# A change to a kernel

A Trainium2 kernel in raw Bass. Each change is traced through the code before it is run; then its result is given, and at the end why.

## The inputs

The reference program's inputs, by name, type and shape:

~~~text
x: float32 [4, 512, 128, 64]
L0_conv_ln_attn_g: float32 [8192]
L0_conv_ln_attn_b: float32 [8192]
L0_conv_ln_freq_g: float32 [8192]
L0_conv_ln_freq_b: float32 [8192]
L0_conv_ln_time_g: float32 [8192]
L0_conv_ln_time_b: float32 [8192]
L0_conv_Wk: float32 [8192, 64]
L0_conv_Wv: float32 [8192, 64]
L0_conv_Wr: float32 [8192, 64]
L0_conv_Wo: float32 [64, 8192]
L0_conv_w_decay: float32 [64]
L0_conv_freq_W: float32 [64, 64, 3]
L0_conv_freq_b: float32 [64]
L0_conv_time_W: float32 [8192, 1, 3]
L0_conv_time_b: float32 [8192]
L0_conv_time_ln_g: float32 [8192]
L0_conv_time_ln_b: float32 [8192]
L0_conv_ffn_W1: float32 [64, 256]
L0_conv_ffn_b1: float32 [256]
L0_conv_ffn_W2: float32 [256, 64]
L0_conv_ffn_b2: float32 [64]
L1_conv_ln_attn_g: float32 [8192]
L1_conv_ln_attn_b: float32 [8192]
L1_conv_ln_freq_g: float32 [8192]
L1_conv_ln_freq_b: float32 [8192]
L1_conv_ln_time_g: float32 [8192]
L1_conv_ln_time_b: float32 [8192]
L1_conv_Wk: float32 [8192, 64]
L1_conv_Wv: float32 [8192, 64]
L1_conv_Wr: float32 [8192, 64]
L1_conv_Wo: float32 [64, 8192]
L1_conv_w_decay: float32 [64]
L1_conv_freq_W: float32 [64, 64, 3]
L1_conv_freq_b: float32 [64]
L1_conv_time_W: float32 [8192, 1, 3]
L1_conv_time_b: float32 [8192]
L1_conv_time_ln_g: float32 [8192]
L1_conv_time_ln_b: float32 [8192]
L1_conv_ffn_W1: float32 [64, 256]
L1_conv_ffn_b1: float32 [256]
L1_conv_ffn_W2: float32 [256, 64]
L1_conv_ffn_b2: float32 [64]
~~~

## The kernel

This version passes the check below.

~~~python
import concourse.bass as bass
from concourse import mybir
from contextlib import ExitStack
F32 = mybir.dt.float32
F32R = mybir.dt.float32r
ALU = mybir.AluOpType
ACT = mybir.ActivationFunctionType
P = 128
LAYERS = 2
BATCH, TIME, FREQ, HID = 4, 512, 128, 64
D = FREQ * HID
STATE = 64
CH = D // P
T = 128
TPB = TIME // T
TILES = BATCH * TPB
GC = 8
NG = CH // GC
HC = GC // 2
NH = CH // HC
NU = 2 * NH
QC = 16
NQ = CH // QC
ZS = NG + 1
EPS = 1e-5
LN_PER_TILE = 4
LN_PER_LAYER = 2 + TILES * LN_PER_TILE
PREP = 17
CHAIN_B = 25
CHAIN_BATCH = 1 + TPB * (51 + CHAIN_B)
CHAIN_LAYER = CHAIN_B + BATCH * CHAIN_BATCH
(G2, B2, G4, B4) = range(4)
(B1, G1, ONE, G3, B3, TB, W0, W1, W2) = range(9)
def build(nc, x_in, out, weights):
    x_mid = nc.dram_tensor("x_mid_dram", [TILES, P, CH, T], F32).ap()
    sources, targets = [x_in, x_mid], [x_mid, out]
    with ExitStack() as ctx:
        def sb(name, shape, dtype=F32):
            return ctx.enter_context(nc.sbuf_tensor(name, shape, dtype))
        def ps(name, shape):
            return ctx.enter_context(nc.psum_tensor(name, shape, F32))
        def sem(name):
            return ctx.enter_context(nc.semaphore(name))
        xt = sb("xt", [P, CH, T + 1])
        xa = [sb(f"xa{i}", [P, QC, T + 1]) for i in range(2)]
        to = sb("to", [P, CH + 2, T + 1])
        w_proj = sb("w_proj", [P, CH, 4 * STATE])
        w_out = sb("w_out", [P, CH // 2, P])
        z = sb("z", [P, 2, GC, T])
        mid = sb("mid", [P, 2, 2, HC * T])
        vec = sb("vec", [P, 4, CH])
        tap = sb("tap", [P, 4, CH])
        head0 = sb("head0", [P, CH, 2])
        head = sb("head", [P, CH, 2])
        w_up = sb("w_up", [P, 4 * HID])
        w_up_hi = sb("w_up_hi", [P, 4 * HID], F32R)
        w_up_lo = sb("w_up_lo", [P, 4 * HID], F32R)
        x3_parts = [[sb(f"x3_parts{i}{par}", [P, HC * T], F32R) for par in range(2)] for i in range(2)]
        w_down = sb("w_down", [P, 2, HID])
        w_main = sb("w_main", [P, P])
        w_edge = sb("w_edge", [P, HID])
        cols = sb("cols", [P, 8])
        ident = sb("ident", [P, P])
        ones = sb("ones", [P, P])
        diag = sb("diag", [P, 2 * T])
        rows = sb("rows", [P, 2 * T])
        rows_b = sb("rows_b", [P, 3 * T])
        stat = sb("stat", [P, 16])
        proj_const = sb("proj_const", [P, 4])
        wo_sum = sb("wo_sum", [P, 1])
        gram_wo = sb("gram_wo", [STATE, 2 * STATE])
        carry = sb("carry", [STATE, 1])
        sr = sb("sr", [P, 2 * T])
        kv = sb("kv", [P, T])
        states = sb("states", [STATE, T])
        wox = sb("wox", [P, T])
        rr = wox[0:STATE, :]
        vlow = diag[0:STATE, 0:T]
        ulast = rows_b[:, 2 * T:3 * T].rearrange("p (c i) -> p c i", i=2)
        fo = mid[:, 0, :, :]
        vecp = z[:, 0, 0:HC + 1, :].rearrange("p a (b c) -> p (a b) c", c=CH)
        pa = ps("pa", [P, 512])
        pg = ps("pg", [P, 512])
        pf = ps("pf", [P, 2, 2, 512])
        py = ps("py", [P, 2, 512])
        attn_ps, conv_ps = pf[:, 0], pf[:, 1]
        tap_ps = pf.rearrange("p s a (c t) -> p s (a c) t", t=T)
        xt_loaded = [sem(f"xt_loaded{q}") for q in range(NQ)]
        xa_loaded = [sem(f"xa_loaded{i}") for i in range(2)]
        stored = [sem(f"stored{q}") for q in range(NQ)]
        w_loaded = sem("w_loaded")
        ones_set = sem("ones_set")
        w_proj_loaded = [sem(f"w_proj_loaded{q}") for q in range(NQ)]
        consts_set = sem("consts_set")
        zeros_set = sem("zeros_set")
        prep_vec = sem("prep_vec")
        prep_act = sem("prep_act")
        prep_mm = sem("prep_mm")
        proj_done = sem("proj_done")
        var_ready = sem("var_ready")
        rstd_ready = sem("rstd_ready")
        diag_ready = sem("diag_ready")
        rows_done = sem("rows_done")
        gate_in = sem("gate_in")
        gate_done = sem("gate_done")
        sr_ready = sem("sr_ready")
        gsr_done = sem("gsr_done")
        quad_ready = sem("quad_ready")
        sums_done = sem("sums_done")
        head_used = sem("head_used")
        u_saved = sem("u_saved")
        chain = sem("chain")
        attn_done = sem("attn_done")
        x1_done = sem("x1_done")
        z_ready = sem("z_ready")
        z_used = sem("z_used")
        conv_done = sem("conv_done")
        fo_done = sem("fo_done")
        x2_done = sem("x2_done")
        gram_done = sem("gram_done")
        to_done = sem("to_done")
        x3_done = sem("x3_done")
        high_done = sem("high_done")
        low_done = sem("low_done")
        up_done = sem("up_done")
        mid_done = sem("mid_done")
        down_done = sem("down_done")
        x4_done = sem("x4_done")
        block = ctx.enter_context(nc.Block())
        N_W_LOADS = 14
        def tile_loop(eng, body):
            with eng.Fori(0, BATCH) as b:
                for k in range(TPB):
                    body(k, b * TPB + k, b)
        @block.sync
        def _(sp):
            def piece(tensor, n, q):
                if isinstance(n, int):
                    return tensor[n, :, q * QC:(q + 1) * QC, :]
                n, ahead = n
                return tensor[ahead:TILES][bass.ds(n, 1), :, q * QC:(q + 1) * QC, :].rearrange("o p c t -> p (o c) t")
            def load_xa(source, n, q, run):
                if not (isinstance(run, int) and run * NQ + q < 2):
                    sp.wait_ge(proj_done, run * NQ + (q - 1))
                sp.dma_start(xa[q % 2][:, :, 0:T], piece(source, n, q)).then_inc(xa_loaded[q % 2], 16)
            def load_xt(source, n, q):
                sp.dma_start(xt[:, q * QC:(q + 1) * QC, 0:T], piece(source, n, q)).then_inc(xt_loaded[q], 16)
            def tile(source, target, layer, n, own, for_xt, after, after2=None):
                it, run = layer * TILES + n, layer * (TILES + 1) + n
                load_xa(source, after, 2, run + 1)
                load_xa(source, after, 3, run + 1)
                if after2 is not None:
                    load_xa(source, after2, 0, run + 2)
                    load_xa(source, after2, 1, run + 2)
                for q in range(NQ):
                    sp.wait_ge(x4_done, it * NH + (q + 1) * (QC // HC))
                    sp.dma_start(piece(target, own, q), xt[:, q * QC:(q + 1) * QC, 0:T]).then_inc(stored[q], 16)
                    if after2 is not None:
                        sp.wait_ge(stored[q], (it + 1) * 16)
                        load_xt(source, for_xt, q)
            for layer in range(LAYERS):
                w = weights[layer]
                if layer:
                    for q in range(NQ):
                        sp.wait_ge(stored[q], layer * TILES * 16)
                    sp.wait_ge(proj_done, layer * (TILES + 1) * NQ)
                    sp.wait_ge(diag_ready, layer * LN_PER_LAYER)
                n = 0
                for dst, src in [
                    (vec[:, :, :], w["vecs"][:, 0:4]), (vecp[:, 0:ONE], w["vecs"][:, 4:6]), (vecp[:, ONE + 1:W2 + 1], w["vecs"][:, 6:12]), (cols[:, :], w["cols"]),
                    (w_main[0:HID, 0:HID], w["freq_w"][1]), (w_main[HID:P, HID:P], w["freq_w"][1]),
                    (w_main[HID:P, 0:HID], w["freq_w"][2]), (w_main[0:HID, HID:P], w["freq_w"][0]),
                    (w_edge[HID:P, :], w["freq_w"][0]), (w_edge[0:HID, :], w["freq_w"][2]),
                    (w_up[0:HID, :], w["ffn_w1"]), (w_up[HID:P, :], w["ffn_w1"]),
                    (w_down[:, :, :], w["ffn_w2"].rearrange("(k p) n -> p k n", p=P)),
                    (w_out[:, :, :], w["w_out"]),
                ]:
                    sp.dma_start(dst, src).then_inc(w_loaded, 16)
                    n += 1
                assert n == N_W_LOADS
                for q in range(NQ):
                    sp.dma_start(w_proj[:, q * QC:(q + 1) * QC, :],
                                 w["w_proj"][:, q * QC:(q + 1) * QC, :]).then_inc(w_proj_loaded[q], 16)
                source, target, run = sources[layer], targets[layer], layer * (TILES + 1)
                for q in range(2):
                    load_xa(source, 0, q, run)
                for q in range(NQ):
                    load_xt(source, 0, q)
                for q in range(2, NQ):
                    load_xa(source, 0, q, run)
                for q in range(2):
                    load_xa(source, 1, q, run + 1)
                with sp.Fori(0, TILES - 2) as n:
                    tile(source, target, layer, n, (n, 0), (n, 1), (n + 1, 0), (n + 2, 0))
                tile(source, target, layer, TILES - 2, TILES - 2, TILES - 1, TILES - 1, 0)
                tile(source, target, layer, TILES - 1, TILES - 1, None, 0)
            for q in range(NQ):
                sp.wait_ge(stored[q], LAYERS * TILES * 16)
        @block.gpsimd
        def _(pool):
            nc.gpsimd.memset(ident[:, :], 0.0).then_inc(consts_set, 1)
            nc.gpsimd.memset(ones[:, :], 1.0).then_inc(consts_set, 1)
            nc.gpsimd.memset(stat[:, 15:16], -0.5).then_inc(consts_set, 1)
            nc.gpsimd.memset(to[:, 0, 0:T], 0.0).then_inc(consts_set, 1)
            nc.gpsimd.memset(to[:, CH + 1, 0:T], 0.0).then_inc(consts_set, 1)
            nc.gpsimd.memset(to[:, :, T:T + 1], 1.0).then_inc(consts_set, 1)
            nc.gpsimd.memset(xt[:, :, T:T + 1], 1.0).then_inc(consts_set, 1)
            nc.gpsimd.memset(xa[0][:, :, T:T + 1], 1.0).then_inc(consts_set, 1)
            nc.gpsimd.memset(xa[1][:, :, T:T + 1], 1.0).then_inc(consts_set, 1)
            pool.wait_ge(consts_set, 1)
            nc.gpsimd.affine_select(out=ident[:, :], in_=ident[:, :], compare_op=ALU.not_equal, fill=1.0,
                                    base=0, pattern=[[-1, P]], channel_multiplier=1).then_inc(consts_set, 1)
            with pool.Fori(0, LAYERS) as layer:
                def rstd(number):
                    pool.wait_ge(var_ready, number)
                    nc.gpsimd.tensor_tensor(stat[:, 6:7], stat[:, 5:6], stat[:, 15:16], ALU.pow).then_inc(rstd_ready, 1)
                for ln in range(2):
                    rstd(layer * LN_PER_LAYER + (ln + 1))
                with pool.Fori(0, TILES) as n:
                    for ln in range(LN_PER_TILE):
                        rstd(layer * LN_PER_LAYER + n * LN_PER_TILE + (2 + ln + 1))
        N_CONSTS = 10
        @block.scalar
        def _(act):
            def halves(s):
                return [(0, HC, 1), (HC, GC, 2)] if s == 0 else [(0, GC, s + 2)]
            def affine(dst, it, phase, s, scale, bias, also=None):
                for i0, i1, count in halves(s):
                    act.wait_ge(z_ready, (it * 3 + phase) * ZS + count)
                    for i in range(i0, i1):
                        c = GC * s + i
                        last = nc.scalar.activation(dst(i), z[:, s % 2, i, :], ACT.Identity,
                                                    bias=bias[:, c:c + 1], scale=scale[:, c:c + 1])
                        if also is not None:
                            last = also(i)
                    last.then_inc(z_used, 1)
            with act.Fori(0, LAYERS) as layer:
                act.wait_ge(w_loaded, (layer + 1) * (N_W_LOADS * 16))
                nc.scalar.activation(cols[0:STATE, 5:6], cols[0:STATE, 4:5], ACT.Exp).then_inc(prep_act, 1)
                act.wait_ge(prep_act, layer * 2 + 1)
                nc.scalar.activation(cols[0:STATE, 6:7], cols[0:STATE, 5:6], ACT.Exp, scale=-1.0).then_inc(prep_act, 1)
                def gate(ib):
                    act.wait_ge(gate_in, ib + 1)
                    nc.scalar.activation(rr, rr, ACT.Tanh, scale=0.5).then_inc(gate_done, 1)
                gate(layer * (TILES + 1))
                def tile(k, n, b):
                    it = layer * TILES + n
                    for s in range(NG + 2):
                        if s < NG:
                            affine(lambda i: to[:, 1 + GC * s + i, 0:T], it, 0, s, vec[:, G2], vec[:, B2])
                        for j in (2 * s - 3, 2 * s - 2):
                            if 0 <= j < NH:
                                act.wait_ge(conv_done, it * NH + (j + 1))
                                if j >= 2:
                                    act.wait_ge(x2_done, it * NH + (j - 1))
                                nc.scalar.activation(fo[:, j % 2, :], conv_ps[:, j % 2, :], ACT.Gelu_apprx_tanh,
                                                     bias=cols[:, 0:1]).then_inc(fo_done, 1)
                    for s in range(NG):
                        if s >= 2:
                            act.wait_ge(to_done, it * NG + (s - 1))
                        affine(lambda i: to[:, 1 + GC * s + i, 0:T], it, 1, s, tap[:, 2], tap[:, 3],
                               lambda i: nc.scalar.activation(tap_ps[:, s % 2, i, 1:T], z[:, s % 2, i, 0:T - 1],
                                                              ACT.Identity, scale=tap[:, 1, GC * s + i:GC * s + i + 1]))
                    def high(j):
                        act.wait_ge(x3_done, it * ZS + (1 if j == 0 else j // 2 + 2))
                        if j >= 2:
                            act.wait_ge(up_done, it * NU + (2 * j - 2))
                        for par in range(2):
                            own = slice(HID * par, HID * (par + 1))
                            nc.scalar.activation(x3_parts[j % 2][par][own, :].rearrange("p (c t) -> p c t", t=T),
                                                 xt[own, HC * j:HC * (j + 1), 0:T], ACT.Identity).then_inc(high_done, 1)
                    for s in range(NG + 2):
                        if s < NG:
                            affine(lambda i: z[:, s % 2, i, :], it, 2, s, vec[:, G4], vec[:, B4])
                        if s == 0:
                            high(0)
                            high(1)
                        if s >= 2:
                            for u in range(4 * (s - 2), 4 * (s - 1)):
                                act.wait_ge(up_done, it * NU + (u + 1))
                                if u >= 2:
                                    act.wait_ge(down_done, it * NU + (u - 1))
                                nc.scalar.activation(mid[:, u % 2], pf[:, u % 2], ACT.Gelu_apprx_tanh,
                                                     bias=cols[:, 1 + u % 2:2 + u % 2]).then_inc(mid_done, 1)
                                if u % 2 == 0 and u // 2 + 2 < NH:
                                    high(u // 2 + 2)
                        if s == 4:
                            gate(layer * (TILES + 1) + n + 1)
                tile_loop(act, tile)
        @block.vector
        def _(dve):
            v = nc.vector
            B_STEPS = (1, 5, 7, 8, 10, 12, 14)
            v.memset(sr[:, :], 0.0).then_inc(zeros_set, 1)
            dve.wait_ge(zeros_set, 1)
            dve.wait_ge(consts_set, N_CONSTS)
            with dve.Fori(0, LAYERS) as layer:
                step = [0]
                def prep(ins):
                    step[0] += 1
                    ins.then_inc(prep_vec, 1)
                    if step[0] < PREP:
                        dve.wait_ge(prep_vec, layer * PREP + step[0])
                v.memset(vecp[:, ONE], 1.0).then_inc(ones_set, 1)
                dve.wait_ge(prep_act, layer * 2 + 2)
                dve.wait_ge(prep_mm, layer * 2 + 1)
                prep(v.tensor_tensor(w_proj[:, :, 0:3 * STATE], w_proj[:, :, 0:3 * STATE],
                                     vecp[:, G1].unsqueeze(2).to_broadcast([P, CH, 3 * STATE]), ALU.mult))
                sums = pg[:, 0:8].rearrange("p (m i) -> p i m", i=4)
                prep(v.tensor_copy(proj_const[:, 0:2], sums[:, 0]))
                prep(v.tensor_scalar(proj_const[:, 2:4], sums[:, 1], -1.0, None, ALU.mult))
                prep(v.tensor_copy(wo_sum[STATE:P, :], pg[STATE:P, 4 + 2:4 + 3]))
                dve.wait_ge(prep_mm, layer * 2 + 2)
                for m in range(2):
                    prep(v.tensor_copy(gram_wo[:, m * STATE:(m + 1) * STATE], pf[0:STATE, 0, 0, 0:STATE]))
                prep(v.tensor_copy(w_up_hi[:, :], w_up[:, :]))
                prep(v.tensor_tensor(w_up_lo[:, :], w_up[:, :], w_up_hi[:, :].bitcast(F32), ALU.subtract))
                for k in range(3):
                    prep(v.tensor_tensor(tap[:, k], vecp[:, G3], vecp[:, W0 + k], ALU.mult))
                prep(v.tensor_tensor(tap[:, 3], vecp[:, W0], vecp[:, W1], ALU.add))
                prep(v.scalar_tensor_tensor(out=head0[:, :, 0], in0=tap[:, 3], scalar=-1.0, in1=vecp[:, B3],
                                            op0=ALU.mult, op1=ALU.mult))
                prep(v.scalar_tensor_tensor(out=head0[:, :, 1], in0=vecp[:, W0], scalar=-1.0, in1=vecp[:, B3],
                                            op0=ALU.mult, op1=ALU.mult))
                prep(v.tensor_tensor(tap[:, 3], tap[:, 3], vecp[:, W2], ALU.add))
                prep(v.tensor_tensor(tap[:, 3], tap[:, 3], vecp[:, B3], ALU.mult))
                prep(v.tensor_tensor(tap[:, 3], tap[:, 3], vecp[:, TB], ALU.add))
                assert step[0] == PREP
                MEAN, SQ, NVAR, VAR, RSTD = 0, 1, 4, 5, 6
                def chain_from(start, n_chain):
                    def link(ins, wait=True):
                        n_chain[0] += 1
                        ins.then_inc(chain, 1)
                        if wait:
                            dve.wait_ge(chain, start + n_chain[0])
                    return link
                def gram_stats(link, bank, at):
                    link(v.scalar_tensor_tensor(out=bank[:, at:at + T], in0=bank[:, at:at + T], scalar=1.0 / D,
                                                in1=ident[:, :], op0=ALU.mult, op1=ALU.mult,
                                                accum_out=stat[:, SQ:SQ + 1]))
                    link(v.tensor_scalar(stat[:, MEAN:MEAN + 1], bank[:, at + T:at + T + 1], 1.0 / D, None, ALU.mult))
                def stats_to_diag(link, ln):
                    link(v.scalar_tensor_tensor(out=stat[:, NVAR:NVAR + 1], in0=stat[:, MEAN:MEAN + 1],
                                                scalar=stat[:, MEAN:MEAN + 1], in1=stat[:, SQ:SQ + 1],
                                                op0=ALU.mult, op1=ALU.subtract))
                    link(v.tensor_scalar(stat[:, NVAR:NVAR + 1], stat[:, NVAR:NVAR + 1], -1.0, 0.0, ALU.mult, ALU.max))
                    v.tensor_scalar(stat[:, VAR:VAR + 1], stat[:, NVAR:NVAR + 1], EPS, None,
                                    ALU.add).then_inc(var_ready, 1)
                    link(v.tensor_scalar(diag[:, T:2 * T], ident[:, :], stat[:, MEAN:MEAN + 1], None, ALU.mult))
                    dve.wait_ge(rstd_ready, ln + 1)
                    v.tensor_scalar(diag[:, 0:T], ident[:, :], stat[:, RSTD:RSTD + 1], None,
                                    ALU.mult).then_inc(diag_ready, 1)
                def take_rows(link, ln, dst, wait=True):
                    dve.wait_ge(rows_done, ln + 1)
                    link(v.tensor_copy(dst, pg[:, 2 * T:4 * T]), wait)
                def b_segments(link, ib, ln, first):
                    def stats_of_x():
                        dve.wait_ge(proj_done, (ib + 1) * NQ)
                        gram_stats(link, pa, 2 * T)
                        stats_to_diag(link, ln)
                    def gate_input():
                        take_rows(link, ln, rows_b[:, 0:2 * T])
                        mean_rstd = rows_b[:, 2 * T:3 * T]
                        link(v.tensor_tensor(mean_rstd, rows_b[:, 0:T], rows_b[:, T:2 * T], ALU.mult))
                        link(v.tensor_tensor(rr, pa[0:STATE, T:2 * T], rows_b[0:STATE, 0:T], ALU.mult))
                        link(v.scalar_tensor_tensor(out=rr, in0=mean_rstd[0:STATE, :],
                                                    scalar=proj_const[0:STATE, 3:4], in1=rr,
                                                    op0=ALU.mult, op1=ALU.add))
                        v.tensor_scalar(rr, rr, proj_const[0:STATE, 1:2], None, ALU.add).then_inc(gate_in, 1)
                    def scan():
                        mean_rstd = rows_b[:, 2 * T:3 * T]
                        link(v.tensor_tensor(kv[:, :], pa[:, 0:T], rows_b[:, 0:T], ALU.mult))
                        link(v.scalar_tensor_tensor(out=kv[:, :], in0=mean_rstd, scalar=proj_const[:, 2:3],
                                                    in1=kv[:, :], op0=ALU.mult, op1=ALU.add))
                        link(v.tensor_scalar(kv[:, :], kv[:, :], proj_const[:, 0:1], None, ALU.add))
                        link(v.tensor_copy(vlow, kv[STATE:P, :]))
                        link(v.tensor_tensor(vlow, kv[0:STATE, :], vlow, ALU.mult))
                        if first:
                            link(v.memset(carry[:, :], 0.0))
                        else:
                            link(v.tensor_copy(carry[:, :], states[:, T - 1:T]))
                        link(v.tensor_tensor_scan(states[:, :], cols[0:STATE, 6:7].to_broadcast([STATE, T]),
                                                  vlow, carry[:, 0:1], ALU.mult, ALU.add))
                        link(v.tensor_scalar(wox[STATE:P, :], pa[STATE:P, T:2 * T], 2.0, None, ALU.mult))
                    def gated_state():
                        dve.wait_ge(gate_done, ib + 1)
                        link(v.tensor_scalar(rr, rr, 0.5, 0.5, ALU.mult, ALU.add))
                        v.tensor_tensor(sr[0:STATE, 0:T], rr, states[:, :], ALU.mult).then_inc(sr_ready, 1)
                        v.tensor_tensor(sr[STATE:P, T:2 * T], rr, states[:, :], ALU.mult).then_inc(sr_ready, 1)
                    def quadratic():
                        dve.wait_ge(gsr_done, ib + 1)
                        link(v.tensor_tensor(wox[STATE:P, :], pg[STATE:P, 0:T], wox[STATE:P, :], ALU.add))
                        v.tensor_tensor(wox[STATE:P, :], wox[STATE:P, :], sr[STATE:P, T:2 * T],
                                        ALU.mult).then_inc(quad_ready, 1)
                    def stats_of_x1():
                        dve.wait_ge(sums_done, ib + 1)
                        for at in range(2):
                            link(v.scalar_tensor_tensor(out=stat[:, at:at + 1], in0=pg[:, T + at:T + at + 1],
                                                        scalar=1.0 / D, in1=stat[:, at:at + 1],
                                                        op0=ALU.mult, op1=ALU.add))
                        stats_to_diag(link, ln + 1)
                    def rows_of_x1():
                        take_rows(link, ln + 1, rows_b[:, 0:2 * T], False)
                    return [stats_of_x, gate_input, scan, gated_state, quadratic, stats_of_x1, rows_of_x1]
                dve.wait_ge(prep_vec, (layer + 1) * PREP)
                steps = [0]
                for segment in b_segments(chain_from(layer * CHAIN_LAYER, steps), layer * (TILES + 1),
                                          layer * LN_PER_LAYER, True):
                    segment()
                assert steps[0] == CHAIN_B, steps[0]
                batch_steps = [0]
                def tile(k, n, b):
                    it = layer * TILES + n
                    x = xt
                    ln = layer * LN_PER_LAYER + n * LN_PER_TILE + 2
                    if k == 0:
                        batch_steps[0] = 0
                    link = chain_from(layer * CHAIN_LAYER + b * CHAIN_BATCH + CHAIN_B, batch_steps)
                    dve.wait_ge(chain, layer * CHAIN_LAYER + b * CHAIN_BATCH + CHAIN_B + batch_steps[0])
                    if k == 0:
                        link(v.tensor_copy(head[:, :, :], head0[:, :, :]))
                    def zs(phase, s):
                        return (it * 3 + phase) * ZS + (s + 2)
                    def normalise(src, c0, s, r):
                        for i0, i1 in ((0, HC), (HC, GC)) if s == 0 else ((0, GC),):
                            mean, rstd = (r[:, at * T:(at + 1) * T].unsqueeze(1).to_broadcast([P, i1 - i0, T])
                                          for at in (1, 0))
                            link(v.tensor_tensor(z[:, s % 2, i0:i1], src[:, c0 + i0:c0 + i1, 0:T], mean, ALU.subtract))
                            v.tensor_tensor(z[:, s % 2, i0:i1], z[:, s % 2, i0:i1], rstd, ALU.mult).then_inc(z_ready, 1)
                    for s in range(NG + 3):
                        if s < NG:
                            xg = x[:, GC * s:GC * (s + 1), 0:T]
                            if GC * s % QC == 0:
                                dve.wait_ge(xt_loaded[GC * s // QC], (it + 1) * 16)
                            dve.wait_ge(attn_done, it * NG + (s + 1))
                            v.tensor_tensor(xg, xg, attn_ps.rearrange("p a (c t) -> p (a c) t", t=T),
                                            ALU.add).then_inc(x1_done, 1)
                            dve.wait_ge(x1_done, it * NG + (s + 1))
                            if s >= 2:
                                dve.wait_ge(z_used, zs(0, s - 2))
                            normalise(x, GC * s, s, rows_b)
                        for j in (2 * (s - 1) - 3, 2 * (s - 1) - 2):
                            if 0 <= j < NH:
                                dve.wait_ge(fo_done, it * NH + (j + 1))
                                xh = x[:, HC * j:HC * (j + 1), 0:T]
                                v.tensor_tensor(xh, xh, fo[:, j % 2].rearrange("p (c t) -> p c t", t=T),
                                                ALU.add).then_inc(x2_done, 1)
                    dve.wait_ge(gram_done, it * 2 + 1)
                    gram_stats(link, pg, 0)
                    stats_to_diag(link, ln)
                    take_rows(link, ln, rows[:, :])
                    for s in range(NG + 1):
                        if s < NG:
                            dve.wait_ge(z_used, zs(1, s - 2) if s >= 2 else zs(0, NG - 2 + s))
                            if s >= 2:
                                dve.wait_ge(to_done, it * NG + (s - 1))
                            normalise(x, GC * s, s, rows)
                        if s >= 1:
                            g = s - 1
                            dve.wait_ge(z_ready, zs(1, g))
                            dve.wait_ge(z_used, zs(1, g))
                            cs = slice(GC * g, GC * (g + 1))
                            v.tensor_copy(ulast[:, cs, :], z[:, g % 2, :, T - 2:T]).then_inc(u_saved, 1)
                            tg = to[:, 1 + GC * g:1 + GC * (g + 1), :]
                            link(v.tensor_tensor(tg[:, :, 1:T], tg[:, :, 1:T], tap_ps[:, g % 2, :, 1:T], ALU.add))
                            v.tensor_tensor(tg[:, :, 0:2], tg[:, :, 0:2], head[:, cs, :], ALU.add).then_inc(head_used, 1)
                            for i in range(GC):
                                c = GC * g + i
                                last = v.scalar_tensor_tensor(
                                    out=tg[:, i, 2:T], in0=z[:, g % 2, i, 0:T - 2], scalar=tap[:, 0, c:c + 1],
                                    in1=tg[:, i, 2:T], op0=ALU.mult, op1=ALU.add)
                            last.then_inc(to_done, 1)
                    dve.wait_ge(u_saved, it * NG + NG)
                    dve.wait_ge(head_used, it * NG + NG)
                    link(v.tensor_tensor(head[:, :, 0], ulast[:, :, 0], tap[:, 0], ALU.mult))
                    link(v.tensor_tensor(head[:, :, 1], ulast[:, :, 1], tap[:, 1], ALU.mult))
                    link(v.tensor_tensor(head[:, :, 0], head[:, :, 0], head[:, :, 1], ALU.add))
                    link(v.tensor_tensor(head[:, :, 1], ulast[:, :, 1], tap[:, 0], ALU.mult))
                    dve.wait_ge(gram_done, it * 2 + 2)
                    gram_stats(link, pg, 0)
                    stats_to_diag(link, ln + 1)
                    take_rows(link, ln + 1, rows[:, :])
                    b_next = b_segments(link, layer * (TILES + 1) + n + 1, ln + 2, k == TPB - 1)
                    def ffn_residual(j):
                        dve.wait_ge(down_done, it * NU + (2 * j + 2))
                        xh = x[:, HC * j:HC * (j + 1), 0:T]
                        v.scalar_tensor_tensor(out=xh, in0=py[:, j % 2].rearrange("p (c t) -> p c t", t=T),
                                               scalar=cols[:, 3:4], in1=xh, op0=ALU.add, op1=ALU.add).then_inc(x4_done, 1)
                    def add_time_conv(s):
                        for i0, i1, count in ((0, HC, 1), (HC, GC, 2)) if s == 0 else ((0, GC, s + 2),):
                            dve.wait_ge(z_used, (it * 3 + 2) * ZS + count)
                            xg = x[:, GC * s + i0:GC * s + i1, 0:T]
                            v.tensor_tensor(xg, xg, z[:, s % 2, i0:i1], ALU.add).then_inc(x3_done, 1)
                    def split(j):
                        for par in range(2):
                            own, other = (slice(HID * p, HID * (p + 1)) for p in (par, 1 - par))
                            part = x3_parts[j % 2][par]
                            dve.wait_ge(high_done, it * (2 * NH) + (2 * j + par + 1))
                            v.tensor_tensor(part[other, :].rearrange("p (c t) -> p c t", t=T),
                                            x[own, HC * j:HC * (j + 1), 0:T],
                                            part[own, :].bitcast(F32).rearrange("p (c t) -> p c t", t=T),
                                            ALU.subtract).then_inc(low_done, 1)
                    normalise(to, 1, 0, rows)
                    add_time_conv(0)
                    for t in range(NH + 3):
                        if t < NH:
                            split(t)
                        if t == 0:
                            normalise(to, 1 + GC, 1, rows)
                        if t >= 3:
                            ffn_residual(t - 3)
                        if t % 2 == 0 and t // 2 + 2 < NG:
                            dve.wait_ge(x3_done, it * ZS + (t // 2 + 2))
                            normalise(to, 1 + GC * (t // 2 + 2), t // 2 + 2, rows)
                        if t % 2 == 1 and t // 2 + 1 < NG:
                            add_time_conv(t // 2 + 1)
                        if t in B_STEPS:
                            b_next[B_STEPS.index(t)]()
                    assert k < TPB - 1 or batch_steps[0] == CHAIN_BATCH, batch_steps[0]
                tile_loop(dve, tile)
        @block.tensor
        def _(pe):
            mm = nc.tensor.matmul
            A_FIRST = 7
            A_HELD = (44, 47)
            B_GROUPS = (0, 3, 4, 5)
            def gram(bank, at, x, c, first, last, **more):
                return mm(bank[:, at:at + T + 1], x[:, c, 0:T], x[:, c, :], start=first, stop=last, **more)
            def project(run, chunks):
                for c in chunks:
                    q, i = c // QC, c % QC
                    x = xa[q % 2]
                    if i == 0:
                        pe.wait_ge(xa_loaded[q % 2], (run * (NQ // 2) + (q // 2 + 1)) * 16)
                    stop = c == CH - 1
                    mm(pa[:, 0:T], w_proj[:, c, 0:P], x[:, i, 0:T], start=c == 0, stop=stop, skip_group_check=True)
                    mm(pa[:, T:2 * T], w_proj[:, c, P:2 * P], x[:, i, 0:T], start=False, stop=stop, skip_group_check=True)
                    last = gram(pa, 2 * T, x, i, False, stop, skip_group_check=True)
                    if i == QC - 1:
                        last.then_inc(proj_done, 1)
            def broadcast_rows(ln):
                pe.wait_ge(diag_ready, ln + 1)
                mm(pg[:, 2 * T:4 * T], ones[:, :], diag[:, :], start=True, stop=True).then_inc(rows_done, 1)
            def b_segments(ib, ln):
                def gram_times_state():
                    pe.wait_ge(sr_ready, ib * 2 + 2)
                    mm(pg[:, 0:T], gram_wo[:, :], sr[0:STATE, 0:T], start=True, stop=True).then_inc(gsr_done, 1)
                def sums():
                    pe.wait_ge(quad_ready, ib + 1)
                    mm(pg[:, T:T + 1], sr[STATE:P, T:2 * T], wo_sum[STATE:P, :], start=True, stop=True)
                    mm(pg[:, T + 1:T + 2], wox[STATE:P, :], ones[STATE:P, 0:1], start=True,
                       stop=True).then_inc(sums_done, 1)
                return [lambda: broadcast_rows(ln), gram_times_state, sums, lambda: broadcast_rows(ln + 1)]
            pe.wait_ge(consts_set, N_CONSTS)
            pe.wait_ge(zeros_set, 1)
            with pe.Fori(0, LAYERS) as layer:
                pe.wait_ge(w_loaded, (layer + 1) * (N_W_LOADS * 16))
                pe.wait_ge(ones_set, layer + 1)
                for c in range(CH):
                    if c % QC == 0:
                        pe.wait_ge(w_proj_loaded[c // QC], (layer + 1) * 16)
                    for m in range(2):
                        last = mm(pg[:, m * 4:m * 4 + 3], w_proj[:, c, m * P:(m + 1) * P], vecp[:, B1:ONE + 1, c],
                                  start=c == 0 and m == 0, stop=c == CH - 1, skip_group_check=True)
                last.then_inc(prep_mm, 1)
                for c in range(CH):
                    last = mm(pf[0:STATE, 0, 0, 0:STATE], w_proj[:, c, 3 * STATE:], w_proj[:, c, 3 * STATE:],
                              start=c == 0, stop=c == CH - 1)
                last.then_inc(prep_mm, 1)
                pe.wait_ge(prep_vec, (layer + 1) * PREP)
                project(layer * (TILES + 1), range(CH))
                for segment in b_segments(layer * (TILES + 1), layer * LN_PER_LAYER):
                    segment()
                def tile(k, n, b):
                    it = layer * TILES + n
                    x = xt
                    ln = layer * LN_PER_LAYER + n * LN_PER_TILE + 2
                    run = layer * (TILES + 1) + n + 1
                    for s in range(NG + 4):
                        if s < NG:
                            if s >= 1:
                                pe.wait_ge(x1_done, it * NG + s)
                            for i in range(GC // 2):
                                last = mm(attn_ps[:, i // 2, (i % 2) * 2 * T:(i % 2 + 1) * 2 * T],
                                          w_out[:, GC * s // 2 + i, :], sr[:, :], start=True, stop=True)
                            last.then_inc(attn_done, 1)
                        for j in (2 * s - 3, 2 * s - 2):
                            if 0 <= j < NH:
                                pe.wait_ge(z_used, it * (3 * ZS) + min(HC * (j + 1) // GC + 2, ZS))
                                if j >= 2:
                                    pe.wait_ge(fo_done, it * NH + (j - 1))
                                c = 1 + HC * j
                                mm(conv_ps[:, j % 2, :], w_main[:, :], to[:, c:c + HC, 0:T], start=True, stop=False)
                                mm(conv_ps[0:HID, j % 2, :], w_edge[HID:P, :], to[HID:P, c - 1:c + HC - 1, 0:T],
                                   start=False, stop=True)
                                mm(conv_ps[HID:P, j % 2, :], w_edge[0:HID, :], to[0:HID, c + 1:c + HC + 1, 0:T],
                                   start=False, stop=True).then_inc(conv_done, 1)
                        for j in (2 * (s - 2) - 3, 2 * (s - 2) - 2):
                            if 0 <= j < NH:
                                pe.wait_ge(x2_done, it * NH + (j + 1))
                                for c in range(HC * j, HC * (j + 1)):
                                    last = gram(pg, 0, x, c, c == 0, c == CH - 1)
                    last.then_inc(gram_done, 1)
                    project(run, range(0, A_FIRST))
                    broadcast_rows(ln)
                    project(run, range(A_FIRST, A_HELD[0]))
                    for g in range(NG):
                        pe.wait_ge(to_done, it * NG + (g + 1))
                        if g == 0:
                            pe.wait_ge(z_ready, it * (3 * ZS) + (ZS + 1))
                        for c in range(GC * g, GC * (g + 1)):
                            last = gram(pg, 0, to, 1 + c, c == 0, c == CH - 1)
                    last.then_inc(gram_done, 1)
                    project(run, range(*A_HELD))
                    broadcast_rows(ln + 1)
                    project(run, range(A_HELD[1], CH))
                    b_next = b_segments(run, ln + 2)
                    def up(u):
                        j, k = u // 2, u % 2
                        if k == 0:
                            pe.wait_ge(low_done, it * (2 * NH) + (2 * j + 2))
                        if u >= 2:
                            pe.wait_ge(mid_done, it * NU + (u - 1))
                        for par in range(2):
                            for i, w in enumerate((w_up_lo, w_up_hi)):
                                last = mm(pf[:, u % 2, par, :], w[:, k * P:(k + 1) * P], x3_parts[j % 2][par][:, :],
                                          start=i == 0, stop=i == 1)
                        last.then_inc(up_done, 1)
                    up(0)
                    for u in range(NU):
                        if u + 1 < NU:
                            up(u + 1)
                        j, k = u // 2, u % 2
                        pe.wait_ge(mid_done, it * NU + (u + 1))
                        if k == 0 and j >= 2:
                            pe.wait_ge(x4_done, it * NH + (j - 1))
                        for par in range(2):
                            last = mm(py[HID * par:HID * (par + 1), j % 2, :], w_down[:, k, :], mid[:, u % 2, par, :],
                                      start=k == 0, stop=k == 1)
                        last.then_inc(down_done, 1)
                        if u % 4 == 3 and u // 4 in B_GROUPS:
                            b_next[B_GROUPS.index(u // 4)]()
                tile_loop(pe, tile)
VECTORS = ["ln_freq_g", "ln_freq_b", "time_ln_g", "time_ln_b",
           "ln_attn_b", "ln_attn_g", "ln_time_g", "ln_time_b", "time_b"]
def kernel(**inputs):
    import numpy as np
    import concourse.bacc as bacc
    from concourse.bass_utils import run_bass_kernel_spmd
    nc = bacc.Bacc("TRN2", target_bir_lowering=False, num_devices=1)
    arrays = {}
    def dram(name, a):
        a = np.ascontiguousarray(a)
        arrays[name] = a
        return nc.dram_tensor(name, a.shape, F32, kind="ExternalInput").ap()
    x = np.asarray(inputs["x"]).reshape(BATCH, TPB, T, CH, P)
    x_in = dram("x_dram", x.transpose(0, 1, 4, 3, 2).reshape(TILES, P, CH, T))
    weights = []
    for layer in range(LAYERS):
        w = {k[len("L0_conv_"):]: np.asarray(a) for k, a in inputs.items() if k.startswith(f"L{layer}_conv_")}
        vecs = np.stack([w[k] for k in VECTORS] + [w["time_W"][:, 0, k] for k in range(3)])
        proj = np.concatenate([w["Wk"], w["Wv"], w["Wr"], w["Wo"].T], axis=1)
        zero = np.zeros(P, vecs.dtype)
        cols = np.stack([np.tile(w["freq_b"], 2), w["ffn_b1"][:P], w["ffn_b1"][P:], np.tile(w["ffn_b2"], 2),
                         np.tile(w["w_decay"], 2), zero, zero, zero], axis=1)
        weights.append({
            "vecs": dram(f"vecs{layer}_dram", vecs.reshape(len(vecs), CH, P).transpose(2, 0, 1)),
            "w_proj": dram(f"w_proj{layer}_dram", proj.reshape(CH, P, 4 * STATE).transpose(1, 0, 2)),
            "w_out": dram(f"w_out{layer}_dram",
                          w["Wo"].reshape(STATE, CH // 2, 2, P).transpose(2, 0, 1, 3).reshape(P, CH // 2, P)),
            "freq_w": dram(f"freq_w{layer}_dram", w["freq_W"].transpose(2, 1, 0)),
            "ffn_w1": dram(f"ffn_w1{layer}_dram", w["ffn_W1"]),
            "ffn_w2": dram(f"ffn_w2{layer}_dram", w["ffn_W2"]),
            "cols": dram(f"cols{layer}_dram", cols),
        })
    out = nc.dram_tensor("out_dram", [TILES, P, CH, T], F32, kind="ExternalOutput").ap()
    build(nc, x_in, out, weights)
    r = run_bass_kernel_spmd(nc, [arrays], core_ids=[0])
    y = r.results[0]["out_dram"].reshape(BATCH, TPB, P, CH, T)
    return np.ascontiguousarray(y.transpose(0, 1, 4, 3, 2).reshape(BATCH, TIME, FREQ, HID))
~~~

## The check

Each version is built for the chip and then run in the instruction-level simulator with its race detector on. The run must end, and the outputs must be finite and agree with the reference within bounds. A version can fail by a data race, a semaphore race, a deadlock, NaN or inf, wrong values, a read of memory that it has not written, or a refusal by the build. The simulator fills memory that was never written with NaN and refuses most reads of bytes that still belong to an earlier tile. The race detector takes semaphore waits and drains, with what follows from them, as order. Queue order serves between TensorE's matmuls and transposes, except in the row-tile case below; on another engine it does not order a compute instruction's write after an earlier compute instruction's read, whatever the distance. It also counts as data races, when nothing orders them, two engines on one PSUM bank and 32-partition quadrant, reads included; two matmuls from different row tiles of one tiling mode into one bank and quadrant; and two Pool instructions in which different Q7 cores both read or both write the same 16 partitions, the cores being counted from each operand's start partition. A wait on an engine's compute instruction covers its earlier compute instructions. Most reads of SBUF or PSUM bytes last written under another tensor's name are refused, padding included.

## Change 1, to the kernel above

~~~diff
--- before.py
+++ after.py
@@ -19,6 +19,7 @@
 HC = GC // 2
 NH = CH // HC
 NU = 2 * NH
+PARTS = 3
 QC = 16
 NQ = CH // QC
 ZS = NG + 1
@@ -55,7 +56,7 @@
         w_up = sb("w_up", [P, 4 * HID])
         w_up_hi = sb("w_up_hi", [P, 4 * HID], F32R)
         w_up_lo = sb("w_up_lo", [P, 4 * HID], F32R)
-        x3_parts = [[sb(f"x3_parts{i}{par}", [P, HC * T], F32R) for par in range(2)] for i in range(2)]
+        x3_parts = [[sb(f"x3_parts{i}{par}", [P, HC * T], F32R) for par in range(2)] for i in range(PARTS)]
         w_down = sb("w_down", [P, 2, HID])
         w_main = sb("w_main", [P, P])
         w_edge = sb("w_edge", [P, HID])
@@ -222,6 +223,7 @@
         N_CONSTS = 10
         @block.scalar
         def _(act):
+            AFFINE_AFTER = 1
             def halves(s):
                 return [(0, HC, 1), (HC, GC, 2)] if s == 0 else [(0, GC, s + 2)]
             def affine(dst, it, phase, s, scale, bias, also=None):
@@ -261,16 +263,18 @@
                         affine(lambda i: to[:, 1 + GC * s + i, 0:T], it, 1, s, tap[:, 2], tap[:, 3],
                                lambda i: nc.scalar.activation(tap_ps[:, s % 2, i, 1:T], z[:, s % 2, i, 0:T - 1],
                                                               ACT.Identity, scale=tap[:, 1, GC * s + i:GC * s + i + 1]))
+                        nc.scalar.activation(ulast[:, GC * s:GC * (s + 1), :], z[:, s % 2, :, T - 2:T],
+                                             ACT.Identity).then_inc(u_saved, 1)
                     def high(j):
                         act.wait_ge(x3_done, it * ZS + (1 if j == 0 else j // 2 + 2))
-                        if j >= 2:
-                            act.wait_ge(up_done, it * NU + (2 * j - 2))
+                        if j >= PARTS:
+                            act.wait_ge(up_done, it * NU + 2 * (j - PARTS + 1))
                         for par in range(2):
                             own = slice(HID * par, HID * (par + 1))
-                            nc.scalar.activation(x3_parts[j % 2][par][own, :].rearrange("p (c t) -> p c t", t=T),
+                            nc.scalar.activation(x3_parts[j % PARTS][par][own, :].rearrange("p (c t) -> p c t", t=T),
                                                  xt[own, HC * j:HC * (j + 1), 0:T], ACT.Identity).then_inc(high_done, 1)
                     for s in range(NG + 2):
-                        if s < NG:
+                        if s < 2:
                             affine(lambda i: z[:, s % 2, i, :], it, 2, s, vec[:, G4], vec[:, B4])
                         if s == 0:
                             high(0)
@@ -284,6 +288,8 @@
                                                      bias=cols[:, 1 + u % 2:2 + u % 2]).then_inc(mid_done, 1)
                                 if u % 2 == 0 and u // 2 + 2 < NH:
                                     high(u // 2 + 2)
+                                if u % 4 == AFFINE_AFTER and s < NG:
+                                    affine(lambda i: z[:, s % 2, i, :], it, 2, s, vec[:, G4], vec[:, B4])
                         if s == 4:
                             gate(layer * (TILES + 1) + n + 1)
                 tile_loop(act, tile)
@@ -333,6 +339,7 @@
                         ins.then_inc(chain, 1)
                         if wait:
                             dve.wait_ge(chain, start + n_chain[0])
+                        return n_chain[0]
                     return link
                 def gram_stats(link, bank, at):
                     link(v.scalar_tensor_tensor(out=bank[:, at:at + T], in0=bank[:, at:at + T], scalar=1.0 / D,
@@ -415,18 +422,24 @@
                     ln = layer * LN_PER_LAYER + n * LN_PER_TILE + 2
                     if k == 0:
                         batch_steps[0] = 0
-                    link = chain_from(layer * CHAIN_LAYER + b * CHAIN_BATCH + CHAIN_B, batch_steps)
-                    dve.wait_ge(chain, layer * CHAIN_LAYER + b * CHAIN_BATCH + CHAIN_B + batch_steps[0])
+                    start = layer * CHAIN_LAYER + b * CHAIN_BATCH + CHAIN_B
+                    link = chain_from(start, batch_steps)
+                    dve.wait_ge(chain, start + batch_steps[0])
                     if k == 0:
                         link(v.tensor_copy(head[:, :, :], head0[:, :, :]))
                     def zs(phase, s):
                         return (it * 3 + phase) * ZS + (s + 2)
-                    def normalise(src, c0, s, r):
+                    def centre(src, c, s, i0, i1, r):
+                        mean = r[:, T:2 * T].unsqueeze(1).to_broadcast([P, i1 - i0, T])
+                        return link(v.tensor_tensor(z[:, s % 2, i0:i1], src[:, c:c + i1 - i0, 0:T], mean,
+                                                    ALU.subtract), wait=False)
+                    def scale(centred, s, i0, i1, r):
+                        rstd = r[:, 0:T].unsqueeze(1).to_broadcast([P, i1 - i0, T])
+                        dve.wait_ge(chain, start + centred)
+                        v.tensor_tensor(z[:, s % 2, i0:i1], z[:, s % 2, i0:i1], rstd, ALU.mult).then_inc(z_ready, 1)
+                    def normalise(src, c, s, r):
                         for i0, i1 in ((0, HC), (HC, GC)) if s == 0 else ((0, GC),):
-                            mean, rstd = (r[:, at * T:(at + 1) * T].unsqueeze(1).to_broadcast([P, i1 - i0, T])
-                                          for at in (1, 0))
-                            link(v.tensor_tensor(z[:, s % 2, i0:i1], src[:, c0 + i0:c0 + i1, 0:T], mean, ALU.subtract))
-                            v.tensor_tensor(z[:, s % 2, i0:i1], z[:, s % 2, i0:i1], rstd, ALU.mult).then_inc(z_ready, 1)
+                            scale(centre(src, c + i0, s, i0, i1, r), s, i0, i1, r)
                     for s in range(NG + 3):
                         if s < NG:
                             xg = x[:, GC * s:GC * (s + 1), 0:T]
@@ -450,19 +463,25 @@
                     stats_to_diag(link, ln)
                     take_rows(link, ln, rows[:, :])
                     for s in range(NG + 1):
+                        g = s - 1
                         if s < NG:
                             dve.wait_ge(z_used, zs(1, s - 2) if s >= 2 else zs(0, NG - 2 + s))
                             if s >= 2:
                                 dve.wait_ge(to_done, it * NG + (s - 1))
-                            normalise(x, GC * s, s, rows)
-                        if s >= 1:
-                            g = s - 1
-                            dve.wait_ge(z_ready, zs(1, g))
+                                dve.wait_ge(u_saved, it * NG + (s - 1))
+                            if s == 0:
+                                normalise(x, 0, 0, rows)
+                            else:
+                                centred = centre(x, GC * s, s, 0, GC, rows)
+                        if g >= 0:
                             dve.wait_ge(z_used, zs(1, g))
                             cs = slice(GC * g, GC * (g + 1))
-                            v.tensor_copy(ulast[:, cs, :], z[:, g % 2, :, T - 2:T]).then_inc(u_saved, 1)
                             tg = to[:, 1 + GC * g:1 + GC * (g + 1), :]
-                            link(v.tensor_tensor(tg[:, :, 1:T], tg[:, :, 1:T], tap_ps[:, g % 2, :, 1:T], ALU.add))
+                            tapped = link(v.tensor_tensor(tg[:, :, 1:T], tg[:, :, 1:T], tap_ps[:, g % 2, :, 1:T],
+                                                          ALU.add), wait=False)
+                            if s < NG:
+                                scale(centred, s, 0, GC, rows)
+                            dve.wait_ge(chain, start + tapped)
                             v.tensor_tensor(tg[:, :, 0:2], tg[:, :, 0:2], head[:, cs, :], ALU.add).then_inc(head_used, 1)
                             for i in range(GC):
                                 c = GC * g + i
@@ -486,34 +505,38 @@
                         xh = x[:, HC * j:HC * (j + 1), 0:T]
                         v.scalar_tensor_tensor(out=xh, in0=py[:, j % 2].rearrange("p (c t) -> p c t", t=T),
                                                scalar=cols[:, 3:4], in1=xh, op0=ALU.add, op1=ALU.add).then_inc(x4_done, 1)
-                    def add_time_conv(s):
-                        for i0, i1, count in ((0, HC, 1), (HC, GC, 2)) if s == 0 else ((0, GC, s + 2),):
-                            dve.wait_ge(z_used, (it * 3 + 2) * ZS + count)
-                            xg = x[:, GC * s + i0:GC * s + i1, 0:T]
-                            v.tensor_tensor(xg, xg, z[:, s % 2, i0:i1], ALU.add).then_inc(x3_done, 1)
-                    def split(j):
+                    def add_time_conv(s, half=0):
+                        i0, i1 = (half * HC, (half + 1) * HC) if s == 0 else (0, GC)
+                        dve.wait_ge(z_used, (it * 3 + 2) * ZS + (half + 1 if s == 0 else s + 2))
+                        xg = x[:, GC * s + i0:GC * s + i1, 0:T]
+                        v.tensor_tensor(xg, xg, z[:, s % 2, i0:i1], ALU.add).then_inc(x3_done, 1)
+                    def low(j):
                         for par in range(2):
                             own, other = (slice(HID * p, HID * (p + 1)) for p in (par, 1 - par))
-                            part = x3_parts[j % 2][par]
+                            part = x3_parts[j % PARTS][par]
                             dve.wait_ge(high_done, it * (2 * NH) + (2 * j + par + 1))
                             v.tensor_tensor(part[other, :].rearrange("p (c t) -> p c t", t=T),
                                             x[own, HC * j:HC * (j + 1), 0:T],
                                             part[own, :].bitcast(F32).rearrange("p (c t) -> p c t", t=T),
                                             ALU.subtract).then_inc(low_done, 1)
                     normalise(to, 1, 0, rows)
-                    add_time_conv(0)
+                    centred = centre(to, 1 + GC, 1, 0, GC, rows)
+                    add_time_conv(0, 0)
+                    scale(centred, 1, 0, GC, rows)
+                    add_time_conv(0, 1)
                     for t in range(NH + 3):
+                        g = t // 2 + 2
+                        if t % 2 == 0 and g < NG:
+                            dve.wait_ge(x3_done, it * ZS + g)
+                            centred = centre(to, 1 + GC * g, g, 0, GC, rows)
                         if t < NH:
-                            split(t)
-                        if t == 0:
-                            normalise(to, 1 + GC, 1, rows)
+                            low(t)
+                        if t % 2 == 0 and g < NG:
+                            scale(centred, g, 0, GC, rows)
                         if t >= 3:
                             ffn_residual(t - 3)
-                        if t % 2 == 0 and t // 2 + 2 < NG:
-                            dve.wait_ge(x3_done, it * ZS + (t // 2 + 2))
-                            normalise(to, 1 + GC * (t // 2 + 2), t // 2 + 2, rows)
-                        if t % 2 == 1 and t // 2 + 1 < NG:
-                            add_time_conv(t // 2 + 1)
+                        if t % 2 == 1 and g - 1 < NG:
+                            add_time_conv(g - 1)
                         if t in B_STEPS:
                             b_next[B_STEPS.index(t)]()
                     assert k < TPB - 1 or batch_steps[0] == CHAIN_BATCH, batch_steps[0]
@@ -623,7 +646,7 @@
                             pe.wait_ge(mid_done, it * NU + (u - 1))
                         for par in range(2):
                             for i, w in enumerate((w_up_lo, w_up_hi)):
-                                last = mm(pf[:, u % 2, par, :], w[:, k * P:(k + 1) * P], x3_parts[j % 2][par][:, :],
+                                last = mm(pf[:, u % 2, par, :], w[:, k * P:(k + 1) * P], x3_parts[j % PARTS][par][:, :],
                                           start=i == 0, stop=i == 1)
                         last.then_inc(up_done, 1)
                     up(0)
~~~

### Trace

1. The diff in order.
 - `PARTS = 3`; `x3_parts` becomes three slot pairs of F32R `[P, 512]`.
 - ScalarE, phase 1: after each group's affine, an Identity copies z's last two columns into `ulast` and increments `u_saved`.
 - ScalarE `high(j)`: slot `j % PARTS`, new `up_done` count.
 - ScalarE, phase 2: affines for s >= 2 move inside the u loop, after `u % 4 == 1`.
 - VectorE: `link` returns its number; `normalise` splits into `centre` (no wait) and `scale` (waits on `chain`).
 - VectorE, phase 1: centre(s), tap add(g), scale(s) interleaved; the `z_ready` wait and VectorE's `ulast` copy go; a `u_saved` wait arrives.
 - VectorE, phase 2: `add_time_conv` takes halves, `split` becomes `low`, centre and scale surround `low`.
 - TensorE `up`: slot `j % PARTS`.

2. Space, bytes per partition. xt 33024, xa 16512, to 34056, w_proj 65536, w_out 16384: 165512. z and mid 16384: 181896. vec, tap, head0, head 3072: 184968. The three w_up tensors 3072: 188040. x3_parts 6 × 2048 = 12288: 200328. w_down, w_main, w_edge 1280; cols 32; ident, ones 1024; diag, rows, rows_b 3584: 206248. stat, proj_const, wo_sum, carry 88; gram_wo 512; sr 1024; kv, states, wox 1536: 209408. The Trainium skill's SBUF page leaves about 208 KiB. The remaining 3400 or so absorb padding of the few small tensors.

3. Does slot 2 of `x3_parts` get written before its first read? `high(2)` writes the own half of `x3_parts[2][par]`, `low(2)` writes the other half after `high_done`, and `up(4)` waits for `low_done` 6. Each half comes from the same name and dtype as before.

4. Can `high(j)` overwrite a slot still streaming? For j = 3 the earlier user is j = 0, ups 0 and 1; the wait is `2 * (3 - 3 + 1)` = 2. For j = 15 the earlier user is j = 12, ups 24 and 25; the wait is 26. For j = 0..2 of a later tile, ScalarE has already passed `up_done` 32 of the previous tile at u = 31. `low` writes the other half only after `high_done`, so it inherits that order.

5. `ulast` is `rows_b[:, 2T:3T]`, also `mean_rstd`. Could ScalarE's write land on a pending VectorE read by `scan`? ScalarE first waits for phase 1's `z_ready`, an increment VectorE issues long after `scan`, whose links each wait. The previous tile's head links also precede it. In reverse, `dve.wait_ge(u_saved, it * NG + NG)` precedes the head reads and the next `gate_input` write. `u_saved` now has only ScalarE increments, eight per tile. Shapes agree: `[P, 8, 2]` on both sides, SBUF to SBUF, legal for ScalarE.

6. The copy reads z after `z_used` has risen. Is z protected then? At s = 2 VectorE waits for `u_saved` base + 1, which is group 0's copy; at s = 7, base + 6, group 5's copy, same slot. Groups 6 and 7 are covered by the base + 8 wait before phase 2 touches z.

7. The removed `z_ready` wait ordered VectorE's scale before its own tap reads of z. VectorE's remaining `dve.wait_ge(z_used, zs(1, g))` is met only after ScalarE has waited on that group's `z_ready` (count g + 2), so the order survives through ScalarE.

8. Phase 1 by hand. s = 0: both halves centred and scaled. s = 1: centre group 1 into z slot 1 after `zs(0, 7)`; then `z_used` zs(1, 0), tap add 0, scale group 1 after `chain` reaches `centred`, then wait for `tapped`, head add, stt ops. s = 2: waits for `zs(1, 0)`, `to_done` 1 and `u_saved` 1; all come from group 0's completed work. s = 8: tap add 7 with no scale. With centre n and tap n + 1 both in flight, can tap satisfy the wait for n early? Both are VectorE instructions, which the skill calls strict FIFO, so n is reached by centre's increment; the later `chain` wait for n + 1 covers tap. Link counts stay 9 per normalise phase plus 8 tap adds, so `CHAIN_BATCH` is unchanged.

9. PSUM in phase 1: ScalarE writes `tap_ps[:, s % 2]`, two banks, after `to_done` s - 1, which follows tap add s - 2. While VectorE reads slot g, ScalarE may write only the other slot's banks. The added copy touches no PSUM.

10. Phase 2 start. Centre of group 1 writes z slot 1; group 7's stt reads are behind `to_done` 8, reached through `gram_done` 2, and its `ulast` copy is behind `u_saved`. `add_time_conv(0, 0)` waits `z_used` 1, `(0, 1)` waits 2, and they raise `x3_done` to 1 and 2. ScalarE's `high(0)` and `high(1)` wait for those before affine(1); neither half needs affine(1), so no circle forms.

11. Steady state of phase 2. t = 0: g = 2 waits `x3_done` 2, covering the adds that read z slot 0; then low(0), scale(2). t = 1: add(1) needs affine(1), placed before the u loop. t = 2: g = 3 waits `x3_done` 3; low(2) needs high(2), issued after u = 0, which needs only low(0). t = 3: low(3) needs high(3), after u = 2; in front of it is affine(2), fed by scale(2) from t = 0. add(2) then needs affine(2). In general high(2m+1) lies behind affine(m+1), fed at t = 2m - 2, and high(2m) needs add(m), made at t = 2m - 1. For m = 6, affine(7) at s = 7 follows u = 21 and is fed at t = 10; add(7) is at t = 13.

12. Does the moved affine trap `gate` or the `b_next` segments? gate stands at s = 4 after u = 11. VectorE's `gate_input` is at t = 5, after low(5), which needs high(5) at u = 6. `gated_state` at t = 8 follows low(8), whose high(8) is at u = 12, after gate. TensorE's gsr after u = 15 needs only `sr_ready` from t = 8. The chain moves forward.

13. The next tile's phase 0 overwrites z: VectorE's final adds were the last reads, and its later `x1_done` wait covers them; ScalarE's affines are behind the adds' `z_used` waits.

14. Weighing: no fault was met. The riskiest access is ScalarE's late read of z for `ulast`, closed by `dve.wait_ge(u_saved, it * NG + (s - 1))` and the full count before phase 2. Some doubt remains over the two outstanding `chain` increments, although both come from one in-order engine. The forecast is a pass.

Verdict before the run: it passes the check (chance of passing: 88 in 100).

### Result

The version passed the check.

## Why change 1 passed

A near version failed with a data race:

~~~text
RaceCondition: Single-core race (core 0)
WRITE(z) without proper synchronization with prior op READ(z) which is Activation instruction #100, but this WRITE is only synchronized with Activation instructions through #99.
Prior Instruction I-718 : ACT Activation out=[dt.float32@rows_b_set+256:[[384, 128], [1, 16]]] in=[dt.float32@z_set+126:[[2048, 128], [128, 8], [1, 2]], 0, 1, 0] func=ActivationFunctionType.Identity  update:S[u_saved]++1
[cut]
~~~

From that version to this one:

~~~diff
--- before.py
+++ after.py
@@ -469,4 +469,5 @@
                             if s >= 2:
                                 dve.wait_ge(to_done, it * NG + (s - 1))
+                                dve.wait_ge(u_saved, it * NG + (s - 1))
                             if s == 0:
                                 normalise(x, 0, 0, rows)
~~~

The place most easily broken is z slot reuse in phase 1. The change moves the `ulast` copy to ScalarE, after `affine`. `z_used` rises with that group's last `tap_ps` activation, so it does not cover the copy issued behind it.

At s = 2, `centre(x, GC * s, s, 0, GC, rows)` overwrites slot 0. The `z_used` wait reaches only group 0's affine work, and `to_done` is VectorE's own increment. Only `dve.wait_ge(u_saved, it * NG + (s - 1))` waits for the copy itself.

The near version lacks exactly that line. Its message names a READ of `z_set+126` writing `rows_b_set+256`, which is group 0's copy from slot 0. The WRITE is synchronized only through #99, one activation before the copy, #100. The writing instruction is cut; likely it is group 2's `centre`.

Before the change the copy ran on VectorE ahead of that group's tap operations, so the wait on `to_done` covered it. Groups 6 and 7 are held by the older wait for `u_saved` at `it * NG + NG`.

The rule comes from the check: only semaphore waits and drains order engines, and a wait on a compute instruction covers it and its engine's earlier compute instructions, not later ones.

On a chip. No chip run of this version is shown, and a pass in the simulator leaves that open.

The trace in hindsight. Step 6 decided it: it saw that the copy reads z after `z_used` has risen, and matched base + 1 at s = 2 to group 0 and base + 6 at s = 7 to group 5, both correct. The near version's race is the one that step closes. Step 14 named the same access as the riskiest. Its remaining doubt, two outstanding `chain` increments from VectorE, is settled for the simulator by the pass, as is the space sum of step 2 for the build. No step rested on left-out lines.

To carry over. To carry over, as a rule: when a read of a reused slot moves to another engine and is issued after the increment that used to release the slot, check that the next writer waits, directly or through another engine's wait, on an increment from that read itself, from a later compute instruction of its engine, or from or behind a later explicit drain of that engine.
